# Tail of the gated MoE kernel: the last token group's second-expert load, shared-expert add and store split into two column halves

A Trainium2 kernel in raw Bass, reviewed for correctness before it was run.

## The reference

~~~python
import numpy as np
import jax
import jax.numpy as jnp
def _softmax(x, axis=-1):
    return jax.nn.softmax(x, axis=axis)
def _gelu(x):
    return jax.nn.gelu(x, approximate=True)
def _silu(x):
    return jax.nn.silu(x)
def _sigmoid(x):
    return jax.nn.sigmoid(x)
def _layernorm(x, axis=-1, eps=1e-05):
    m = jnp.mean(x, axis=axis, keepdims=True)
    v = jnp.var(x, axis=axis, keepdims=True)
    return (x - m) / jnp.sqrt(v + eps)
def _scatter_add(tgt, idx, src, axis=0):
    return tgt.at[idx].add(src)
def _segment_sum(src, seg, n):
    return jax.ops.segment_sum(src, seg, n)
kernel_name = 'mk_flamingo_gated_d1_seqx_r8_c4bdaf'
def setup_inputs(seed: int=0):
    np.random.seed(seed)
    _w = jnp.asarray
    def _rec_inputs():
        import jax
        import jax.numpy as jnp
        _rk = jax.random.key(seed)
        x = -0.0003929 + 0.9999 * jax.random.normal(jax.random.fold_in(_rk, 1), (64, 64, 128), jnp.float32)
        _lenS = 64 - jax.random.randint(jax.random.fold_in(_rk, 7), (64,), 0, max(1, 64 // 4) + 1, jnp.int32)
        _lenS2 = 64 - jax.random.randint(jax.random.fold_in(_rk, 8), (64,), 0, max(1, 64 // 4) + 1, jnp.int32)
        _ctx_1024P = jax.random.normal(jax.random.fold_in(_rk, 11), (64, 16, 128), jnp.float32)
        _ctx_1024c = jax.random.dirichlet(jax.random.fold_in(_rk, 511), 0.3 * jnp.ones((16,), jnp.float32), (64, 64))
        _ctx_1024t = jnp.einsum('bsk,bkd->bsd', _ctx_1024c, _ctx_1024P)
        _ctx_1024t = _ctx_1024t * jax.lax.rsqrt(jnp.mean(jnp.square(_ctx_1024t)) + 1e-12) * 0.953939
        ctx_1024 = 2.81802e-05 + 1.00001 * (_ctx_1024t + 0.3 * jax.random.normal(jax.random.fold_in(_rk, 611), (64, 64, 128), jnp.float32))
        _g = jax.random.normal(jax.random.fold_in(_rk, 9001), (2, 1), jnp.float32)
        _g = jnp.sign(_g) * jnp.maximum(jnp.abs(_g), 1.0) + (_g == 0) * 1.0
        g_xattn = _g[0]
        g_ffn = _g[1]
        return (x, ctx_1024, g_xattn, g_ffn)
    x, ctx_1024, g_xattn, g_ffn = _rec_inputs()
    def _L0_xattn_setup():
        import jax, jax.numpy as jnp
        import numpy as np
        B, L, D = (4, 512, 128)
        key = jax.random.key(seed)
        k1, k2 = jax.random.split(key)
        Q = jax.random.normal(k1, (B, L, D), dtype=jnp.float32)
        K = jax.random.normal(k2, (B, L, D), dtype=jnp.float32)
        return {'Q': Q, 'K': K}
    _L0_xattn_all = _L0_xattn_setup()
    _L0_xattn_in = {k: v for k, v in _L0_xattn_all.items() if k in ()}
    del _L0_xattn_all
    def _L0_ffn_setup():
        import jax, jax.numpy as jnp
        import numpy as np
        D_MODEL = 128
        N_EXPERTS = 8
        TOP_K = 2
        HIDDEN = 4 * D_MODEL
        key = jax.random.key(seed)
        ks = jax.random.split(key, 6)
        B, S = (2, 256)
        x = jax.random.normal(ks[0], (B, S, D_MODEL), dtype=jnp.float32)
        shared_w1 = jax.random.normal(ks[1], (HIDDEN, D_MODEL), dtype=jnp.float32) * 0.02
        shared_w2 = jax.random.normal(ks[2], (D_MODEL, HIDDEN), dtype=jnp.float32) * 0.02
        experts_w1 = jax.random.normal(ks[3], (N_EXPERTS, HIDDEN, D_MODEL), dtype=jnp.float32) * 0.02
        experts_w2 = jax.random.normal(ks[4], (N_EXPERTS, D_MODEL, HIDDEN), dtype=jnp.float32) * 0.02
        gate_w = jax.random.normal(ks[5], (N_EXPERTS, D_MODEL), dtype=jnp.float32) * 0.02
        return {'x': x, 'shared_w1': shared_w1, 'shared_w2': shared_w2, 'experts_w1': experts_w1, 'experts_w2': experts_w2, 'gate_w': gate_w}
    _L0_ffn_all = _L0_ffn_setup()
    _L0_ffn_in = {k: v for k, v in _L0_ffn_all.items() if k in ('shared_w1', 'shared_w2', 'experts_w1', 'experts_w2', 'gate_w')}
    del _L0_ffn_all
    return {'x': x, 'ctx_1024': ctx_1024, 'g_xattn': g_xattn, 'g_ffn': g_ffn, 'L0_ffn_shared_w1': _L0_ffn_in['shared_w1'], 'L0_ffn_shared_w2': _L0_ffn_in['shared_w2'], 'L0_ffn_experts_w1': _L0_ffn_in['experts_w1'], 'L0_ffn_experts_w2': _L0_ffn_in['experts_w2'], 'L0_ffn_gate_w': _L0_ffn_in['gate_w']}
def reference(x, ctx_1024, g_xattn, g_ffn, L0_ffn_shared_w1, L0_ffn_shared_w2, L0_ffn_experts_w1, L0_ffn_experts_w2, L0_ffn_gate_w):
    import jax
    import jax.numpy as jnp
    def _L0_xattn_ref(Q, K):
        import jax, jax.numpy as jnp
        import numpy as np
        B, L, D = (4, 512, 128)
        scores = jnp.einsum('btd,bsd->bts', K, K)
        Lq = Q.shape[1]
        mask = jnp.tril(jnp.ones((Lq, Lq), dtype=scores.dtype))
        scores = scores * mask[None, :, :]
        Q_proj = jnp.einsum('bts,bsd->btd', scores, Q)
        return Q + Q_proj
    def _L0_ffn_ref(x, shared_w1, shared_w2, experts_w1, experts_w2, gate_w):
        import jax, jax.numpy as jnp
        import numpy as np
        D_MODEL = 128
        N_EXPERTS = 8
        TOP_K = 2
        HIDDEN = 4 * D_MODEL
        B, S, D = x.shape
        T = B * S
        x_flat = x.reshape(T, D)
        shared = jnp.einsum('td,dh->th', x_flat, shared_w1.T)
        shared = jnp.einsum('th,hd->td', jax.nn.silu(shared), shared_w2.T)
        gate_logits = x_flat @ gate_w.T
        top_k_gates, top_k_idx = jax.lax.top_k(gate_logits, TOP_K)
        top_k_gates = jax.nn.softmax(top_k_gates, axis=1)
        gates = jnp.zeros((T, N_EXPERTS), dtype=x.dtype)
        gates = gates.at[jnp.arange(T)[:, None], top_k_idx].set(top_k_gates)
        h = jnp.einsum('td,ehd->teh', x_flat, experts_w1)
        expert_out = jnp.einsum('teh,edh->ted', jax.nn.silu(h), experts_w2)
        selected = jnp.einsum('ted,te->td', expert_out, gates)
        return (shared + selected).reshape(B, S, D)
    x = x + jnp.tanh(g_xattn[0]) * _L0_xattn_ref(_layernorm(x, axis=-1), ctx_1024)
    x = x + jnp.tanh(g_ffn[0]) * _L0_ffn_ref(_layernorm(x, axis=-1), L0_ffn_shared_w1, L0_ffn_shared_w2, L0_ffn_experts_w1, L0_ffn_experts_w2, L0_ffn_gate_w)
    return x
_drawn_inputs = setup_inputs
def setup_inputs(seed=0):
    import zlib
    import numpy as np
    out = dict(_drawn_inputs(seed))
    spreads = {}
    factors = {'L0_ffn_shared_w1': 24.876,
     'L0_ffn_shared_w2': 21.879,
     'L0_ffn_experts_w1': 32.011,
     'L0_ffn_experts_w2': 28.559,
     'L0_ffn_gate_w': 32.069}
    for name, (base, spread) in spreads.items():
        noise = np.random.default_rng([zlib.crc32(name.encode()), seed]).standard_normal(out[name].shape)
        drawn = base * np.exp(spread * noise) if base else spread * noise
        out[name] = jnp.asarray(drawn.astype(out[name].dtype))
    for name, factor in factors.items():
        out[name] = (out[name] * factor).astype(out[name].dtype)
    return out
~~~

## The kernel before

This version passed the check below.

Parts that the change does not touch are left out, as marked.

~~~python
import concourse.bass as bass
from concourse import mybir
from contextlib import ExitStack
def flamingo_gated_moe(nc, xP, ctxT, g_both, sw1T, sw2T, w1T, w2T, gateT, outP):
    f32 = mybir.dt.float32
    bf16 = mybir.dt.bfloat16
    i32 = mybir.dt.int32
    u32 = mybir.dt.uint32
    ALU = mybir.AluOpType
    ACT = mybir.ActivationFunctionType
    AX = mybir.AxisListType.X
    ds = bass.ds
    P = 128
    S = 64
    D = 128
    T = xP.shape[1]
    H = sw1T.shape[1]
    E = gateT.shape[1]
    K = 2
    TILES = T // P
    HC = H // P
    G = 4
    GROUPS = TILES // G
    GW = G * D
    EPS = 1e-5
    PARTS = 2
    GB = 4
    GC = 6
    STAGES = 3
    STAGE_TILES = (K * GB * G, (GROUPS - GB) * G, (GROUPS - GB) * G)
    FIRST_TILES = STAGE_TILES[0] + STAGE_TILES[1]
    KINDS = 4
    SEGMENTS = KINDS * E
    USED = (K * T + E * (P - 1)) // P
    def whole_pairs(tiles):
        return -(-(tiles * P - E * (2 * P - 1)) // (2 * P))
    PAIRS = whole_pairs(FIRST_TILES)
    FULL = 2 * PAIRS
    EARLY = 2 * whole_pairs(STAGE_TILES[0])
    FIRST_DONE = FIRST_TILES + E - 1
    GC_DONE = FIRST_DONE + (GC - GB) * G
    SPARE = USED - K * TILES
    P_SHIFT = P.bit_length() - 1
    PADS = E + SPARE
    REGION = T + P
    RANKED = 8
    ID, TOP, AT = D, D + 1, D + 1 + RANKED
    ROW = AT + RANKED
    X_RING = 12
    W_RING = 8
    Y_RING = 12
    H_SLOTS = 6
    SET = 4
    X_SETS = 3
    T_AHEAD = 6
    COMBINE_AT = FIRST_DONE + 3
    UNITS = 2 * HC
    UNTIL = (7, 14, 20, 27, 33, 40, 46, 52)
    LEAD = ((52, 54), (54, 56), (57, 58), (59, 60))
    LAST = GROUPS - 1
    sets = [range(max(0, a), min(USED, a + SET)) for a in range(FULL % SET - SET, USED, SET)]
    SETS = len(sets)
    set_of = {b: s for s, blocks in enumerate(sets) for b in blocks}
    set_from = {blocks[0]: s for s, blocks in enumerate(sets)}
    WEIGHTS = PAIRS + USED - FULL
# ... lines 66 to 71 left out
    UP_BANKS, Y_BANKS = ((1, 2), (1, 2, 5, 6)), ((3, 7), (3, 7, 4))
# ... lines 73 to 80 left out
    LOADS = ((0, 1), (1, 2), (2, 4), (4, 6), (6, 8))
    load_of = [next(i for i, (a, b) in enumerate(LOADS) if a <= g < b) for g in range(GROUPS)]
    stack = ExitStack()
    with stack:
        def sb(name, shape, dt=f32):
            return stack.enter_context(nc.sbuf_tensor(name, shape, dt))
        def sem(name):
            return stack.enter_context(nc.semaphore(name))
        x_dram = nc.dram_tensor("expert_rows", ((E + 1) * REGION, ROW), f32, kind="Internal").ap()
        y_dram = nc.dram_tensor("y_rows", (K * T + PADS * P, D), f32, kind="Internal").ap()
# ... lines 91 to 112 left out
        ones_s = sb("ones_s", [P, SEGMENTS])
        tanh_g = sb("tanh_g", [P, 2])
        stats = sb("stats", [P, 2, 2, G, 6])
        mv = sb("mv", [P, GROUPS + 3, 2, G, 2])
# ... lines 117 to 125 left out
        unused = sb("unused", [P, 2])
        q = sb("q", [P, 2, GW])
        scores = sb("scores", [P, 2, GW])
        sT = sb("sT", [P, 2, HC, GW])
        pick = sb("pick", [P, GROUPS, G, K, E])
        tally = sb("tally", [P, G + PARTS * E * (G + 1)], bf16)
# ... lines 132 to 160 left out
        is_second = sb("is_second", [P, USED])
        gap = sb("gap", [P, USED])
        side = sb("side", [P, USED])
        margin = sb("margin", [P, USED])
        half_g = sb("half_g", [P, 1])
        tanh_gap = sb("tanh_gap", [P, USED])
        gate = sb("gate", [P, USED])
        dest = sb("dest", [P, USED], i32)
        x_ring = sb("x_ring", [P, X_RING, ROW])
        xT = sb("xT", [D, X_SETS, SET * P])
        hT = sb("hT", [P, H_SLOTS, H])
        y = sb("y", [P, Y_RING, D])
        bank = [stack.enter_context(nc.psum_tensor(f"bank{i}", [P, 512], f32)) for i in range(8)]
        ps_s, ps_q, ps_n = bank[0], bank[1], bank[2]
        ps_logit, ps_pos = bank[3][:, 0:G * E], bank[3][:, G * E:(1 + PARTS) * G * E]
        ps_gc = bank[3][:, (1 + PARTS) * G * E:(1 + PARTS) * G * E + E]
        ps_early = bank[3][:, (1 + PARTS) * G * E + E:(1 + PARTS) * G * E + 2 * E]
        ps_so, ps_sup = [bank[4], bank[7]] * (GROUPS // 2), [bank[5], bank[6]]
        ps_last_sup, ps_last_so = [bank[1], bank[2], bank[5], bank[6]], bank[0]
        ps_x = bank[0]
        shared = kT
        second_rows = [nT[:, g * GW:(g + 1) * GW] for g in range(LAST)] + [q[:, 0]]
        consts_ready = sem("consts_ready")
        pool_steps = sem("pool_steps")
        g_in = sem("g_in")
        gT_in = sem("gT_in")
        x_in = [sem(f"x_in{i}") for i in range(len(LOADS))]
        ctx_in = [sem(f"ctx_in{i}") for i in range(len(LOADS))]
        sw_in = sem("sw_in")
        w2_in = sem("w2_in")
        tanh_done = sem("tanh_done")
        s_psum = sem("s_psum")
        scores_done = sem("scores_done")
        warm_ready = sem("warm_ready")
        stats1_part = sem("stats1_part")
        stats1_done = sem("stats1_done")
        shift1_done = sem("shift1_done")
# ... lines 198 to 221 left out
        padded_out = sem("padded_out")
        gap_done = sem("gap_done")
        gate_done = sem("gate_done")
        sup_psum = sem("sup_psum")
        sT_done = sem("sT_done")
        sdown_done = sem("sdown_done")
        shared_out = sem("shared_out")
        shared_done = sem("shared_done")
        x_loaded = [sem(f"x_loaded{j}") for j in range(X_RING)]
        scattered = [sem(f"scattered{j}") for j in range(Y_RING)]
        w1_in = [sem(f"w1_in{j}") for j in range(W_RING)]
        xT_psum = sem("xT_psum")
        xT_done = sem("xT_done")
        up_psum = sem("up_psum")
        hT_done = sem("hT_done")
        y_psum = sem("y_psum")
        y_done = sem("y_done")
        y_loaded = [[sem(f"y_loaded{k}_{g}") for g in range(GROUPS)] for k in range(K)]
        half_done = sem("half_done")
        out_done = sem("out_done")
        stored = sem("stored")
        def at_least(eng, semaphore, value):
            if value > 0:
                eng.wait_ge(semaphore, value)
        def last_of(s):
            return sets[s][-1] + 1
        def stage_of(g, k):
            return 0 if g < GB else 1 + k
        def ps_up(b):
            return bank[bank_of(b, UP_BANKS)]
        def ps_y(b):
            return bank[bank_of(b, Y_BANKS)][:, 0:D]
        def group(g):
            return slice(g * GW, (g + 1) * GW)
        def tile(g, t):
            return slice(g * GW + t * D, g * GW + (t + 1) * D)
        def in_range(g):
            return 0 <= g < GROUPS
        def first(g):
            return g, 1
        def second(g):
            return g + 2, 0
        def units_of(step):
            return range(UNTIL[step - 1] if step else 0, UNTIL[step])
        block = stack.enter_context(nc.Block())
        @block.sync
        def _(sp):
            for i, (a, b) in enumerate(LOADS):
                if i == 2:
                    sp.wait_ge(x_in[1], 16)
                sp.dma_start(xres[:, a * GW:b * GW], xP[:, a * GW:b * GW]).then_inc(x_in[i], 16)
                if i >= 2:
                    sp.dma_start(kT[:, a * GW:b * GW], ctxT[:, a * GW:b * GW]).then_inc(ctx_in[i], 16)
                if i == 2:
                    sp.dma_start(sw1[:, :], sw1T).then_inc(sw_in, 16)
                    sp.dma_start(sw2[:, :], sw2T).then_inc(sw_in, 16)
            for half in range(2):
                cols = slice(half * E * H // 2, (half + 1) * E * H // 2)
                sp.dma_start(w2[:, cols], w2T[:, cols]).then_inc(w2_in, 16)
            sp.wait_ge(consts_ready, 3)
            sp.dma_start(x_dram[E * REGION:E * REGION + SPARE * P, :].rearrange("(i p) d -> p i d", p=P), pad[:, E:, :]).then_inc(padded_out, 16)
# ... lines 283 to 306 left out
            def y_complete(until):
                for j in range(Y_RING):
                    sp.wait_ge(scattered[j], 16 * len(range(j, until, Y_RING)))
            def load_y(k, g):
                sp.dma_start(second_rows[g] if k else kT[:, group(g)], y_by_token[k][:, group(g)]).then_inc(y_loaded[k][g], 16)
            def store(g):
                sp.wait_ge(out_done, g + 1)
                sp.dma_start(outP[:, group(g)], xres[:, group(g)]).then_inc(stored, 16)
            for i in range(4):
                load_w1(i)
# ... lines 317 to 322 left out
            for b in range(USED):
# ... lines 324 to 333 left out
                        sp.wait_ge(padded_out, 16 * (E + 1))
                        sp.wait_ge(x_scattered[2], 16 * STAGE_TILES[2])
                    load_x(set_from[b] + X_SETS)
                if b == COMBINE_AT:
                    sp.wait_ge(shared_done, LAST)
                    y_complete(FIRST_DONE)
                if b >= COMBINE_AT:
                    for k, g in early_y[2 * (b - COMBINE_AT):2 * (b - COMBINE_AT + 1)]:
                        load_y(k, g)
                if 0 <= b - COMBINE_AT - 6 < GB:
                    store(b - COMBINE_AT - 6)
                if b == GC_DONE + 3:
                    y_complete(GC_DONE)
                    for g in range(GB, GC):
                        load_y(1, g)
            for g in range(GB, GC):
                store(g)
            y_complete(USED)
            for g in range(GC, GROUPS):
                load_y(1, g)
            for g in range(GC, GROUPS):
                store(g)
            sp.wait_ge(stored, 16 * GROUPS)
        @block.gpsimd
        def _(pool):
            step = [0]
            def chained(instruction):
                step[0] += 1
                instruction.then_inc(pool_steps, 1)
                pool.wait_ge(pool_steps, step[0])
            chained(pool.memset(minus_half[:, :], -0.5))
            chained(pool.memset(ident[:, :], 0.0))
            chained(pool.affine_select(out=ident[:, :], in_=ident[:, :], compare_op=ALU.not_equal, fill=1.0,
                                       base=0, pattern=[[-1, P]], channel_multiplier=1))
            chained(pool.memset(ident4[:, :, :], 0.0))
            chained(pool.affine_select(out=ident4[:, :, :], in_=ident4[:, :, :], compare_op=ALU.not_equal, fill=1.0,
                                       base=0, pattern=[[0, G], [-1, P]], channel_multiplier=1))
            chained(pool.memset(mask[:, :], 1.0))
            chained(pool.affine_select(out=mask[:, :], in_=mask[:, :], compare_op=ALU.is_ge, fill=0.0,
                                       base=0, pattern=[[1, P]], channel_multiplier=-1))
            chained(pool.affine_select(out=mask[:, S:P], in_=mask[:, S:P], compare_op=ALU.is_ge, fill=0.0,
                                       base=-S, pattern=[[0, P - S]], channel_multiplier=1))
            pool.memset(unused[:, 0:1], 0.0).then_inc(consts_ready, 1)
            def norm(slot_kind, done):
                slot, kind = slot_kind
                chained(pool.tensor_tensor(rstd[:, slot, kind], var_eps[:, slot, kind], minus_half[:, :], ALU.pow))
                pool.tensor_tensor(shift[:, slot, kind], neg_mean[:, slot, kind], rstd[:, slot, kind], ALU.mult).then_inc(done, 1)
            def norm1(g):
                pool.wait_ge(stats1_done, g + 1)
# ... lines 383 to 439 left out
            def scatter_y(b):
                j = b % Y_RING
                pool.wait_ge(y_done, b + 1)
                pool.indirect_dma_start(out=y_dram[:, :],
                                        out_offset=bass.IndirectOffsetOnAxis(ap=dest[:, b:b + 1], axis=0),
                                        in_=y[:, j], in_offset=None).then_inc(scattered[j], 16)
            for b in range(USED):
                scatter_y(b)
# ... lines 448 to 455 left out
        def _(act):
            act.dma_start(kT[:, 0:GW], ctxT[:, 0:GW]).then_inc(ctx_in[0], 16)
            act.dma_start(kT[:, GW:2 * GW], ctxT[:, GW:2 * GW]).then_inc(ctx_in[1], 16)
            act.dma_start(tanh_g[:, :], g_both).then_inc(g_in, 16)
            act.dma_start(gT[:, :], gateT).then_inc(gT_in, 16)
            act.preload_act_table(ACT.Silu)
# ... lines 462 to 480 left out
            def evacuate_nT(g):
                act.wait_ge(nT_psum, g + 1)
                act.activation(nT[:, group(g)], ps_n[:, :], ACT.Copy).then_inc(nT_done, 1)
            def after_units(some):
                for u in some:
                    g, j = divmod(u, UNITS)
                    if j % 2 == 0 and in_range(g):
                        i = HC * g + j // 2
                        act.wait_ge(sup_psum, i + 1)
                        at_least(act, sdown_done, g - 1)
                        act.activation(sT[:, g % 2, j // 2], ps_sup[i % 2][:, :], ACT.Silu).then_inc(sT_done, 1)
                    if j == UNITS - 1 and in_range(g - 1):
                        act.wait_ge(sdown_done, g)
                        act.activation(shared[:, group(g - 1)], ps_so[g - 1][:, :], ACT.Copy, scale=tanh_g[:, 1:2])\
                            .then_inc(shared_out, 1)
            centre_and_scale(0)
            act.wait_ge(g_in, 16)
            act.activation(tanh_g[:, :], tanh_g[:, :], ACT.Tanh).then_inc(tanh_done, 1)
            act.wait_ge(tanh_done, 1)
            act.activation(half_g[:, :], tanh_g[:, 1:2], ACT.Copy, scale=0.5).then_inc(tanh_done, 1)
            act.wait_ge(tanh_done, 2)
            centre_and_scale(1)
# ... lines 503 to 522 left out
            def set_gates(s):
                act.wait_ge(gap_done, s + 1)
                cols = slice(sets[s][0], last_of(s))
                act.activation(tanh_gap[:, cols], gap[:, cols], ACT.Tanh, scale=0.5).then_inc(gate_done, 1)
                act.wait_ge(gate_done, 2 * s + 1)
                act.activation(gate[:, cols], tanh_gap[:, cols], ACT.Identity, bias=half_g[:, :], scale=half_g[:, :])\
                    .then_inc(gate_done, 1)
            def silu(b):
# ... lines 531 to 533 left out
            def evacuate_y(b):
                act.wait_ge(y_psum, b + 1)
                at_least(act, scattered[b % Y_RING], 16 * (b // Y_RING))
                act.wait_ge(gate_done, 2 * (set_of[b] + 1))
                act.activation(y[:, b % Y_RING], ps_y(b), ACT.Copy, scale=gate[:, b:b + 1]).then_inc(y_done, 1)
            after_units(range(*LEAD[0]))
            after_units(range(*LEAD[1]))
            silu(0)
            after_units(range(*LEAD[2]))
            silu(1)
            after_units(range(*LEAD[3]))
            for b in range(USED):
                if b in set_from:
                    set_gates(set_from[b])
                after_units(units_before(b))
                for a in range(b + up_ahead(b - 1), min(b + up_ahead(b) + 1, USED)):
                    silu(a)
                evacuate_y(b)
            act.wait_ge(sdown_done, LAST - 1)
            for c in range(HC):
                act.wait_ge(sup_psum, HC * LAST + c + 1)
                act.activation(sT[:, LAST % 2, c], ps_last_sup[c][:, :], ACT.Silu).then_inc(sT_done, 1)
        @block.vector
        def _(dve):
            step = [0]
            def chained(instruction):
                step[0] += 1
                instruction.then_inc(route, 1)
                dve.wait_ge(route, step[0])
            def mean_variance(g, slot_kind, which, part_done):
                slot, kind = slot_kind
                for t in range(G):
                    dve.bn_stats(stats[:, which, g % 2, t, :], xres[:, tile(g, t)]).then_inc(part_done, 1)
                dve.wait_ge(part_done, G * (2 * g + 1))
                for t in range(G):
                    dve.bn_aggr(mv[:, slot, kind, t, :], stats[:, which, g % 2, t, :]).then_inc(part_done, 1)
                dve.wait_ge(part_done, G * (2 * g + 2))
            def for_power(slot_kind):
                slot, kind = slot_kind
                dve.tensor_scalar(neg_mean[:, slot, kind], mv[:, slot, kind, :, 0], -1.0, None, ALU.mult)
                return dve.tensor_scalar(var_eps[:, slot, kind], mv[:, slot, kind, :, 1], EPS, None, ALU.add)
            def statistics1(g):
                dve.wait_ge(x_in[load_of[g]], 16)
                mean_variance(g, first(g), 0, stats1_part)
            def norms(slots, kinds):
                out, var = rstd[:, slots, kinds], var_eps[:, slots, kinds]
                bits, sq = half_bits[:, :, kinds], square[:, :, kinds]
                chained(dve.tensor_scalar(var, mv[:, slots, kinds, :, 1], EPS, None, ALU.add))
                chained(dve.tensor_scalar(bits, var.bitcast(i32), 1, None, ALU.logical_shift_right))
                chained(dve.tensor_scalar(out.bitcast(i32), bits, -1.0, float(0x5f3759df), ALU.mult, ALU.add))
                for _ in range(3):
                    chained(dve.tensor_tensor(sq, out, out, ALU.mult))
                    chained(dve.scalar_tensor_tensor(out=sq, in0=sq, scalar=-0.5, in1=var, op0=ALU.mult, op1=ALU.mult))
                    chained(dve.scalar_tensor_tensor(out=out, in0=sq, scalar=1.5, in1=out, op0=ALU.add, op1=ALU.mult))
                return dve.scalar_tensor_tensor(out=shift[:, slots, kinds], in0=mv[:, slots, kinds, :, 0], scalar=-1.0,
                                                in1=out, op0=ALU.mult, op1=ALU.mult)
            def mask_scores(g):
                if g == 0:
# ... lines 592 to 594 left out
                dve.tensor_tensor(scores[:, g % 2].rearrange("p (t d) -> p t d", d=P),
                                  ps_s[:, :].rearrange("p (t d) -> p t d", d=P),
                                  mask[:, :].unsqueeze(1).to_broadcast([P, G, P]), ALU.mult).then_inc(scores_done, 1)
            def residual(g):
                if g == 0:
                    dve.wait_ge(tanh_done, 1)
                dve.wait_ge(attn_psum, g + 1)
                dve.scalar_tensor_tensor(out=xres[:, group(g)], in0=ps_q[:, :], scalar=tanh_g[:, 0:1],
                                         in1=xres[:, group(g)], op0=ALU.mult, op1=ALU.add).then_inc(x1_done, 1)
                dve.wait_ge(x1_done, g + 1)
                mean_variance(g, second(g), 1, stats2_part)
            def add_shared(g):
                dve.wait_ge(shared_out, g + 1)
                dve.tensor_tensor(xres[:, group(g)], xres[:, group(g)], shared[:, group(g)], ALU.add).then_inc(shared_done, 1)
            def choose(g):
                tiles = slice(g * G, (g + 1) * G)
                if g == 0:
                    dve.wait_ge(consts_ready, 2)
# ... lines 613 to 635 left out
            def place(g):
# ... lines 637 to 647 left out
                else:
                    dve.tensor_tensor(placed[:, :, :, :].rearrange("p t k e -> p t (k e)"),
                                      pick[:, g].rearrange("p t k e -> p t (k e)"), at, ALU.mult).then_inc(pos_read, 1)
                dve.wait_ge(pos_read, g + 1)
                if g < GB:
# ... lines 653 to 660 left out
            def place_second():
                chained(dve.tensor_tensor(offset_at[:, :, :], pick[:, GB:, :, 1, :].rearrange("p g t e -> p (g t) e"),
                                          count[:, 0:E].unsqueeze(1).to_broadcast([P, (GROUPS - GB) * G, E]), ALU.mult))
                chained(dve.tensor_reduce(offset[:, :], offset_at[:, :, :], AX, ALU.add))
                dve.tensor_tensor(slot[:, GB * G:, 1], second_at[:, :], offset[:, :], ALU.add).then_inc(slots_done, 1)
            def whole_blocks(segments, shift):
                chained(dve.tensor_scalar(rows_i[:, segments], rows_i[:, segments], shift, shift, ALU.logical_shift_right,
# ... lines 668 to 708 left out
            def region_ends():
# ... lines 710 to 712 left out
                chained(dve.tensor_tensor(until[:, total], count[:, 0:E], count[:, E:], ALU.add))
                dve.tensor_tensor(end_row[:, :], until[0:1, total], region_row[0:1, 0:E], ALU.add).then_inc(end_row_done, 1)
            def tables_rest():
                chained(dve.tensor_scalar(rows_i[:, E:], until[:, :], float(P - 1), None, ALU.add))
                whole_blocks(slice(E, SEGMENTS), P_SHIFT)
                chained(dve.tensor_tensor(length[:, E:], rows[:, E:], rows[:, 0:SEGMENTS - E], ALU.subtract))
                chained(dve.tensor_tensor(starts[:, E:SEGMENTS], region_row[:, :], rows[:, 0:SEGMENTS - E], ALU.add))
                chained(dve.tensor_tensor(gain[:, :], starts[:, 1:], starts[:, 0:SEGMENTS], ALU.subtract))
                chained(dve.tensor_tensor(gain[:, :], gain[:, :], length[:, :], ALU.subtract))
                chained(dve.tensor_tensor_scan(upto[:, :], ones_s[:, :], length[:, :], float(EARLY * P), ALU.mult, ALU.add))
                look_up(FULL, USED, SEGMENTS, base[0:1, :])
            dve.memset(warm[:, :], 0.0).then_inc(warm_ready, 1)
# ... lines 725 to 742 left out
            for s in range(GROUPS):
# ... lines 744 to 753 left out
                else:
                    if in_range(s + 2):
                        residual(s + 2)
                    if in_range(s + 1):
                        norms(slice(s + 3, s + 5), slice(0, 2) if in_range(s + 3) else slice(0, 1)).then_inc(pairs_done, 1)
                    choose(s)
                    if in_range(s + 3):
# ... lines 761 to 763 left out
                        tables_early()
            def evacuate_xT(s):
                blocks = len(sets[s])
                dve.wait_ge(xT_psum, s + 1)
                at_least(dve, up_psum, last_of(s - X_SETS) if s >= X_SETS else 0)
                dve.tensor_copy(xT[:, s % X_SETS, 0:blocks * P], ps_x[:, 0:blocks * P]).then_inc(xT_done, 1)
                cols = slice(sets[s][0], last_of(s))
                ring = slice(s % X_SETS * SET, s % X_SETS * SET + blocks)
                chained(dve.tensor_tensor(is_second[:, cols], x_ring[:, ring, AT + 1].bitcast(u32), expert_of[:, cols], ALU.is_equal))
                chained(dve.tensor_tensor(margin[:, cols], x_ring[:, ring, TOP], x_ring[:, ring, TOP + 1], ALU.subtract))
                chained(dve.scalar_tensor_tensor(out=dest[:, cols], in0=is_second[:, cols], scalar=float(T),
                                                 in1=x_ring[:, ring, ID], op0=ALU.mult, op1=ALU.add))
                chained(dve.tensor_scalar(side[:, cols], is_second[:, cols], -2.0, 1.0, ALU.mult, ALU.add))
                dve.tensor_tensor(gap[:, cols], side[:, cols], margin[:, cols], ALU.mult).then_inc(gap_done, 1)
            def add_first(g):
                dve.wait_ge(y_loaded[0][g], 16)
                dve.tensor_tensor(xres[:, group(g)], xres[:, group(g)], kT[:, group(g)], ALU.add).then_inc(half_done, 1)
            def add_second(g):
                dve.wait_ge(half_done, g + 1 + (g == LAST))
                dve.wait_ge(y_loaded[1][g], 16)
                dve.tensor_tensor(xres[:, group(g)], xres[:, group(g)], second_rows[g], ALU.add).then_inc(out_done, 1)
            for b in range(-T_AHEAD, USED):
                if b + T_AHEAD in set_from:
                    evacuate_xT(set_from[b + T_AHEAD])
                    if set_from[b + T_AHEAD] == 1:
                        count_rows()
                        early_rows()
                        tables_full()
                        place_second()
                        region_ends()
                    if set_from[b + T_AHEAD] == X_SETS:
                        tables_rest()
                    if 0 <= set_from[b + T_AHEAD] - 2 < LAST:
                        add_shared(set_from[b + T_AHEAD] - 2)
                if COMBINE_AT + 3 <= b < COMBINE_AT + 3 + GB:
                    add_first(b - COMBINE_AT - 3)
                    add_second(b - COMBINE_AT - 3)
            def add_last_shared():
                dve.wait_ge(sdown_done, GROUPS)
                dve.wait_ge(half_done, GROUPS)
                dve.scalar_tensor_tensor(out=xres[:, group(LAST)], in0=ps_last_so[:, :], scalar=tanh_g[:, 1:2],
                                         in1=xres[:, group(LAST)], op0=ALU.mult, op1=ALU.add).then_inc(half_done, 1)
            for g in range(GB, GROUPS):
                add_first(g)
            for g in range(GB, LAST):
                add_second(g)
            add_last_shared()
            add_second(LAST)
        @block.tensor
        def _(pe):
            def score(g):
                pe.wait_ge(ctx_in[load_of[g]], 16)
                if g == 0:
                    pe.wait_ge(consts_ready, 1)
                at_least(pe, scores_done, g)
                pe.matmul(ps_s[:, :], ident4[:, 0], ident4[:, :, :].rearrange("p t d -> p (t d)"), start=True, stop=False,
                          skip_group_check=True)
                for t in range(G):
                    k_t = kT[:, tile(g, t)]
                    last = pe.matmul(ps_s[:, t * P:(t + 1) * P], k_t, k_t, start=False, stop=(t == G - 1),
                                     skip_group_check=True)
                last.then_inc(s_psum, 1)
            def apply_scores(g):
                pe.wait_ge(scores_done, g + 1)
                at_least(pe, x1_done, g)
                for t in range(G):
                    pe.wait_ge(q_done, G * g + t + 1)
                    cols = slice(t * P, (t + 1) * P)
                    last = pe.matmul(ps_q[:, cols], scores[:, g % 2, cols], q[:, g % 2, cols], start=True, stop=True)
                last.then_inc(attn_psum, 1)
            def transpose_n(g):
                at_least(pe, nT_done, g)
                for t in range(G):
                    pe.wait_ge(n_done, G * g + t + 1)
                    last = pe.transpose(ps_n[:, t * P:(t + 1) * P], n[:, g * G + t, 0:D], ident[:, :])
                last.then_inc(nT_psum, 1)
            def logits(g):
                if g == 0:
# ... lines 842 to 844 left out
                for t in range(G):
                    last = pe.matmul(ps_logit[:, t * E:(t + 1) * E], nT[:, tile(g, t)], gT[:, :], start=True, stop=True)
                last.then_inc(logit_psum, 1)
            def positions(g):
                if g == 0:
# ... lines 850 to 855 left out
                share = region_share[:, :, :, :].rearrange("p a e t -> p (a e) t")[:, 0:apart]
                last = pe.matmul(out, ones[:, :], share, start=False, stop=True)
                if g == GB - 1:
                    last = pe.matmul(ps_early, ones[:, :], so_far[:, 0:E, G], start=True, stop=True)
                if g == GC - 1:
                    last = pe.matmul(ps_gc, ones[:, :], so_far[:, E:, G], start=True, stop=True)
                last.then_inc(pos_psum, 1)
            def counts():
                pe.wait_ge(pos_read, GROUPS)
                pe.matmul(ps_pos[:, 0:PARTS * E], ones[:, :], so_far[:, :, G], start=True, stop=True)\
                    .then_inc(count_psum, 1)
            def shared_units(some):
                for u in some:
                    g, j = divmod(u, UNITS)
                    if j % 2 == 0 and in_range(g):
                        i = HC * g + j // 2
                        if i == 0:
                            pe.wait_ge(sw_in, 32)
                        at_least(pe, sT_done, i - 1)
                        pe.matmul(ps_sup[i % 2][:, :], sw1[:, j // 2 * P:(j // 2 + 1) * P], nT[:, group(g)],
                                  start=True, stop=True).then_inc(sup_psum, 1)
                    if j % 2 == 1 and in_range(g - 1):
                        t = j // 2
                        cols = slice(t * P, (t + 1) * P)
                        pe.wait_ge(sT_done, HC * g)
                        at_least(pe, shared_out, g - 2)
                        for c in range(HC):
                            last = pe.matmul(ps_so[g - 1][:, cols], sT[:, (g - 1) % 2, c, cols], sw2[:, c * D:(c + 1) * D],
                                             start=(c == 0), stop=(c == HC - 1))
                        if t == G - 1:
                            last.then_inc(sdown_done, 1)
            def keep_warm(times):
                for _ in range(times):
# ... lines 889 to 925 left out
            def transpose_rows(s):
# ... lines 927 to 929 left out
                for i, b in enumerate(sets[s]):
# ... lines 931 to 933 left out
                    last = pe.transpose(ps_x[:, i * P:(i + 1) * P], x_ring[:, j, 0:D], ident[:, :])
                last.then_inc(xT_psum, 1)
            weight_reg = [pe.alloc_register(f"pe_weight{i}") for i in range(4)]
            def set_weights(b):
                pe.reg_load(weight_reg[b % 4], weight_at[0:1, b:b + 1])
            def up(b):
# ... lines 940 to 949 left out
                else:
                    pe.wait_ge(sT_done, HC * LAST)
                i = first_of(w) - sets[s][0]
                width = 2 * P if b < FULL else P
                for j in range(H // width):
                    c = (b % 2) * (HC // 2) + j if b < FULL else j
                    last = pe.matmul(ps_up(b)[:, j * width:(j + 1) * width],
                                     w1_ring[:, w % W_RING, c * P:(c + 1) * P],
                                     xT[:, s % X_SETS, i * P:i * P + width], start=True, stop=True)
                last.then_inc(up_psum, 1)
            def hidden(b, c):
                if b < FULL:
                    at = (c % (HC // 2)) * 2 * P + (b % 2) * P
                    return hT[:, (b - b % 2 + c // (HC // 2)) % H_SLOTS, at:at + P]
                return hT[:, b % H_SLOTS, c * P:(c + 1) * P]
            def down(b):
                at = pe.snap(weight_reg[b % 4], min_val=0, max_val=(E - 1) * H)
# ... lines 967 to 971 left out
                elif bank_of(b, Y_BANKS) == 7:
                    pe.wait_ge(shared_out, LAST - 1)
                else:
                    pe.wait_ge(shared_out, LAST)
                for c in range(HC):
                    last = pe.matmul(ps_y(b), hidden(b, c), w2[:, ds(at + c * D, D)],
                                     start=(c == 0), stop=(c == HC - 1))
                last.then_inc(y_psum, 1)
            pe.wait_ge(w2_in, 32)
            pe.wait_ge(tables_done, 1)
# ... lines 982 to 991 left out
            for b in range(USED):
                if set_from.get(b + T_AHEAD, 0) > 1:
                    transpose_rows(set_from[b + T_AHEAD])
                if b + 2 == EARLY:
                    pe.wait_ge(tables_done, 2)
                if b + 2 == FULL:
                    pe.wait_ge(tables_done, 3)
                if b + 2 < USED:
                    set_weights(b + 2)
                shared_units(units_before(b))
                for a in range(b + up_ahead(b - 1), min(b + up_ahead(b) + 1, USED)):
                    up(a)
                down(b)
            pe.wait_ge(hT_done, USED)
            for c in range(HC):
                pe.matmul(ps_last_sup[c][:, :], sw1[:, c * P:(c + 1) * P], nT[:, group(LAST)], start=True, stop=True)\
                    .then_inc(sup_psum, 1)
            pe.wait_ge(xT_done, SETS)
            pe.wait_ge(sT_done, HC * GROUPS)
            for t in range(G):
                cols = slice(t * P, (t + 1) * P)
                for c in range(HC):
                    last = pe.matmul(ps_last_so[:, cols], sT[:, LAST % 2, c, cols], sw2[:, c * D:(c + 1) * D],
                                     start=(c == 0), stop=(c == HC - 1))
            last.then_inc(sdown_done, 1)
def kernel(**inputs):
    import numpy as np
    import concourse.bacc as bacc
    from concourse.bass_utils import run_bass_kernel_spmd
    P = 128
    x = np.asarray(inputs["x"])
    B, S, D = x.shape
    T = B * S
    w1, w2 = np.asarray(inputs["L0_ffn_experts_w1"]), np.asarray(inputs["L0_ffn_experts_w2"])
    sw1, sw2 = np.asarray(inputs["L0_ffn_shared_w1"]), np.asarray(inputs["L0_ffn_shared_w2"])
    E, H, _ = w1.shape
    laid_out = {
        "xP": x.reshape(T // P, P, D).transpose(1, 0, 2).reshape(P, T),
        "ctxT": np.asarray(inputs["ctx_1024"]).reshape(T, D).T,
        "g_both": np.broadcast_to(np.stack([np.asarray(inputs["g_xattn"])[0], np.asarray(inputs["g_ffn"])[0]]), (P, 2)),
        "sw1T": sw1.T,
        "sw2T": sw2.reshape(D, H // P, P).transpose(2, 1, 0).reshape(P, H),
        "w1T": w1.transpose(2, 0, 1).reshape(D, E * H),
        "w2T": w2.reshape(E, D, H // P, P).transpose(3, 0, 2, 1).reshape(P, E * H),
# ... lines 1036 to 1039 left out
    for name, a in laid_out.items():
        a = np.ascontiguousarray(a)
        arrays[f"in_{name}"] = a
        args.append(nc.dram_tensor(f"in_{name}", a.shape, mybir.dt.from_np(a.dtype), kind="ExternalInput").ap())
    out = nc.dram_tensor("out", (P, T), mybir.dt.float32, kind="ExternalOutput").ap()
    flamingo_gated_moe(nc, *args, out)
    r = run_bass_kernel_spmd(nc, [arrays], core_ids=[0])
    return r.results[0]["out"].reshape(P, T // P, D).transpose(1, 0, 2).reshape(B, S, D)
~~~

## The change

The change shortens the end of the kernel, where the last 512-column group waits for its second-expert rows, its shared-expert output and its store. The group is cut into two 256-column halves. SP and ACT each load and store one half, and the shared down-projection writes one PSUM bank per half, so that VectorE can add the first half while TensorE still computes the second. The expert rows are now added before the shared output, and the down-projection starts as each SiLU chunk arrives.

~~~diff
--- before.py
+++ after.py
@@ -175,9 +175,9 @@
         ps_logit, ps_pos = bank[3][:, 0:G * E], bank[3][:, G * E:(1 + PARTS) * G * E]
         ps_gc = bank[3][:, (1 + PARTS) * G * E:(1 + PARTS) * G * E + E]
         ps_early = bank[3][:, (1 + PARTS) * G * E + E:(1 + PARTS) * G * E + 2 * E]
         ps_so, ps_sup = [bank[4], bank[7]] * (GROUPS // 2), [bank[5], bank[6]]
-        ps_last_sup, ps_last_so = [bank[1], bank[2], bank[5], bank[6]], bank[0]
+        ps_last_sup, ps_last_so = [bank[1], bank[2], bank[5], bank[6]], [bank[0], bank[1]]
         ps_x = bank[0]
         shared = kT
         second_rows = [nT[:, g * GW:(g + 1) * GW] for g in range(LAST)] + [q[:, 0]]
         consts_ready = sem("consts_ready")
@@ -236,8 +236,10 @@
         hT_done = sem("hT_done")
         y_psum = sem("y_psum")
         y_done = sem("y_done")
         y_loaded = [[sem(f"y_loaded{k}_{g}") for g in range(GROUPS)] for k in range(K)]
+        last_y_loaded = [sem(f"last_y_loaded{half}") for half in range(2)]
+        last_added = sem("last_added")
         half_done = sem("half_done")
         out_done = sem("out_done")
         stored = sem("stored")
         def at_least(eng, semaphore, value):
@@ -254,8 +256,12 @@
         def group(g):
             return slice(g * GW, (g + 1) * GW)
         def tile(g, t):
             return slice(g * GW + t * D, g * GW + (t + 1) * D)
+        def half_cols(half):
+            return slice(half * GW // 2, (half + 1) * GW // 2)
+        def last_cols(half):
+            return slice(LAST * GW + half * GW // 2, LAST * GW + (half + 1) * GW // 2)
         def in_range(g):
             return 0 <= g < GROUPS
         def first(g):
             return g, 1
@@ -348,13 +354,16 @@
                         load_y(1, g)
             for g in range(GB, GC):
                 store(g)
             y_complete(USED)
-            for g in range(GC, GROUPS):
+            sp.dma_start(second_rows[LAST][:, half_cols(0)], y_by_token[1][:, last_cols(0)]).then_inc(last_y_loaded[0], 16)
+            for g in range(GC, LAST):
                 load_y(1, g)
-            for g in range(GC, GROUPS):
+            for g in range(GC, LAST):
                 store(g)
-            sp.wait_ge(stored, 16 * GROUPS)
+            sp.wait_ge(last_added, 2)
+            sp.dma_start(outP[:, last_cols(1)], xres[:, last_cols(1)]).then_inc(stored, 16)
+            sp.wait_ge(stored, 16 * (GROUPS + 1))
         @block.gpsimd
         def _(pool):
             step = [0]
             def chained(instruction):
@@ -552,8 +561,13 @@
             act.wait_ge(sdown_done, LAST - 1)
             for c in range(HC):
                 act.wait_ge(sup_psum, HC * LAST + c + 1)
                 act.activation(sT[:, LAST % 2, c], ps_last_sup[c][:, :], ACT.Silu).then_inc(sT_done, 1)
+            for j in range(Y_RING):
+                act.wait_ge(scattered[j], 16 * len(range(j, USED, Y_RING)))
+            act.dma_start(second_rows[LAST][:, half_cols(1)], y_by_token[1][:, last_cols(1)]).then_inc(last_y_loaded[1], 16)
+            act.wait_ge(last_added, 1)
+            act.dma_start(outP[:, last_cols(0)], xres[:, last_cols(0)]).then_inc(stored, 16)
         @block.vector
         def _(dve):
             step = [0]
             def chained(instruction):
@@ -778,9 +792,9 @@
             def add_first(g):
                 dve.wait_ge(y_loaded[0][g], 16)
                 dve.tensor_tensor(xres[:, group(g)], xres[:, group(g)], kT[:, group(g)], ALU.add).then_inc(half_done, 1)
             def add_second(g):
-                dve.wait_ge(half_done, g + 1 + (g == LAST))
+                dve.wait_ge(half_done, g + 1)
                 dve.wait_ge(y_loaded[1][g], 16)
                 dve.tensor_tensor(xres[:, group(g)], xres[:, group(g)], second_rows[g], ALU.add).then_inc(out_done, 1)
             for b in range(-T_AHEAD, USED):
                 if b + T_AHEAD in set_from:
@@ -797,19 +811,28 @@
                         add_shared(set_from[b + T_AHEAD] - 2)
                 if COMBINE_AT + 3 <= b < COMBINE_AT + 3 + GB:
                     add_first(b - COMBINE_AT - 3)
                     add_second(b - COMBINE_AT - 3)
-            def add_last_shared():
-                dve.wait_ge(sdown_done, GROUPS)
-                dve.wait_ge(half_done, GROUPS)
-                dve.scalar_tensor_tensor(out=xres[:, group(LAST)], in0=ps_last_so[:, :], scalar=tanh_g[:, 1:2],
-                                         in1=xres[:, group(LAST)], op0=ALU.mult, op1=ALU.add).then_inc(half_done, 1)
+            def add_last_half(half):
+                cols = last_cols(half)
+                dve.wait_ge(last_y_loaded[half], 16)
+                dve.wait_ge(half_done, GROUPS + half)
+                dve.tensor_tensor(xres[:, cols], xres[:, cols], second_rows[LAST][:, half_cols(half)], ALU.add)\
+                    .then_inc(half_done, 1)
+            def add_last_shared(half):
+                cols = last_cols(half)
+                dve.wait_ge(half_done, GROUPS + 1 + half)
+                dve.wait_ge(sdown_done, LAST + half)
+                dve.scalar_tensor_tensor(out=xres[:, cols], in0=ps_last_so[half][:, half_cols(half)], scalar=tanh_g[:, 1:2],
+                                         in1=xres[:, cols], op0=ALU.mult, op1=ALU.add).then_inc(last_added, 1)
             for g in range(GB, GROUPS):
                 add_first(g)
             for g in range(GB, LAST):
                 add_second(g)
-            add_last_shared()
-            add_second(LAST)
+            add_last_half(0)
+            add_last_half(1)
+            add_last_shared(0)
+            add_last_shared(1)
         @block.tensor
         def _(pe):
             def score(g):
                 pe.wait_ge(ctx_in[load_of[g]], 16)
@@ -1006,15 +1029,18 @@
             for c in range(HC):
                 pe.matmul(ps_last_sup[c][:, :], sw1[:, c * P:(c + 1) * P], nT[:, group(LAST)], start=True, stop=True)\
                     .then_inc(sup_psum, 1)
             pe.wait_ge(xT_done, SETS)
-            pe.wait_ge(sT_done, HC * GROUPS)
             for t in range(G):
+                half = t // (G // 2)
                 cols = slice(t * P, (t + 1) * P)
                 for c in range(HC):
-                    last = pe.matmul(ps_last_so[:, cols], sT[:, LAST % 2, c, cols], sw2[:, c * D:(c + 1) * D],
+                    if t == 0:
+                        pe.wait_ge(sT_done, HC * LAST + c + 1)
+                    last = pe.matmul(ps_last_so[half][:, cols], sT[:, LAST % 2, c, cols], sw2[:, c * D:(c + 1) * D],
                                      start=(c == 0), stop=(c == HC - 1))
-            last.then_inc(sdown_done, 1)
+                if t % (G // 2) == G // 2 - 1:
+                    last.then_inc(sdown_done, 1)
 def kernel(**inputs):
     import numpy as np
     import concourse.bacc as bacc
     from concourse.bass_utils import run_bass_kernel_spmd
~~~

## The check

The check is the build for the chip, then a run in the instruction-level simulator with its race detector on. The run must end, and the outputs must be finite and agree with the reference within bounds. The ways it can end:

A. it passes
B. a data race: two accesses to the same memory (SBUF, PSUM or DRAM) that nothing orders, a PSUM bank conflict among them
C. a semaphore race: a wait that different increments can meet, or an increment or clear that is not ordered with a wait and can change what the wait sees
D. deadlock or hang: instructions wait on each other for ever, whether the build finds the cycle, the simulator stops, or the run times out
E. NaN or inf turns up in an output or on the way
F. wrong values: finite, but they differ from the reference by more than the check allows
G. a read of memory that was never written or still holds another tile's data, or an access out of bounds
H. the build refuses the kernel: no space, an operand or instruction that the hardware rules do not allow, or a check of the builder such as low-precision accumulation
I. the chip stops the program with an error

## The review, before the run

Sizes: T = 4096, GROUPS = 8, LAST = 7, G = 4, HC = 4, GW = 512, so a half is 256 columns, or two tiles.

**PSUM banks of the last shared output (`ps_last_so`, banks 0 and 1).** TensorE writes them and VectorE reads them in `add_last_shared(half)`. The only direct edge is `dve.wait_ge(sdown_done, LAST + half)`, so the count must be worked out.

- `shared_units` increments `sdown_done` once per group, at `t == G - 1`, for `g - 1` = 0..6. ACT confirms the numbering: before it evacuates group g-1 it runs `act.wait_ge(sdown_done, g)`. Group 6 therefore brings the count to 7.
- The old tail added one increment, and VectorE waited for `GROUPS` = 8. That agrees.
- The new tail adds two increments, after t = 1 and t = 3. Half 0 is announced by 8 and half 1 by 9.
- The new waits are 7 for half 0 and 8 for half 1. Each is one short. Group 6 already satisfies the first, and half 0's completion satisfies the second.

Could another chain cover this? Before `add_last_shared(0)`, VectorE has passed `last_y_loaded[0]`, `last_y_loaded[1]` and `half_done` 9.

- The loads follow the `scattered` waits, which follow `y_done` and the last `down(b)`.
- ACT's load also follows ACT's `sup_psum` waits up to 32.
- All of these are earlier in TensorE's program than the final `pe.matmul(ps_last_so[half][:, cols], ...)`. TensorE still has to wait for `sT_done` and run 16 matmuls.
- Nothing VectorE waits on follows the matmuls of the half it reads. `half_done` is incremented only by VectorE.

So VectorE's read of bank 0 columns 0:256 is unordered with TensorE's writes there. Its read of bank 1 columns 256:512 is ordered only after half 0. The scatter and load may make VectorE late, but lateness is not an ordering. If the two overlap, they meet in one bank and quadrant, which the Trainium skill's PSUM page describes as a collision. This place deserves the least trust.

**Bank 1 reused as output after serving as `ps_last_sup[0]`.** Half 1 starts at t = 2. By then TensorE has passed `sT_done` 32 in the t = 0 loop, so ACT has finished all four reads. Safe.

**Bank 0 after `ps_x`.** `pe.wait_ge(xT_done, SETS)` remains in place. Safe.

**`sT` chunks.** For t = 0, chunk c waits for `HC * LAST + c + 1` = 29..32, and later tiles run after 32. Safe. ACT's overwrite of slot 1 is held by `sdown_done` 6, when group 5 is done. Safe.

**`half_done`.** Eight `add_first` calls give 8. `add_last_half` waits for 8 and then 9, and raises the count to 9 and then 10. `add_last_shared` waits for 9 and then 10. Every read-modify-write of `xres` is ordered.

**`out_done` and stores.** Groups 0..6 give 7, and `store(6)` needs 7. `stored` receives 7 group stores plus 2 half stores, which is 9 × 16 = 144 and equals `16 * (GROUPS + 1)`. `last_added` 1 releases ACT's store of half 0 and 2 releases SP's store of half 1. Both are sound.

**Loads into `q[:, 0]`.** Both issuing engines wait for every scatter: SP through `y_complete(USED)` and ACT through the same totals. Each half has its own semaphore and disjoint columns. Safe.

**Deadlock.** ACT finishes its SiLUs before it waits on all the scatters, and Pool's scatters depend on earlier `y_done`. No cycle was found.

**Shapes and build.** `half_cols` and `last_cols` are both 256 wide, and `ps_last_so[half][:, half_cols(half)]` matches tiles 0,1 and 2,3. Three more semaphores are a small addition. Each accumulation group finishes before the next one starts in its bank.

**Numerics.** Only the order of the additions changes. Banks 0 and 1 hold old finite data, so an early read would give wrong values rather than NaN.

Chances: A 4%, B 87%, C 2%, D 1%, E 1%, F 3%, G 1%, H 1%, I 0%.

Forecast: B

## The result

The version failed with a data race.

~~~text
PsumBankConflict: PSUM bank conflict (core 0): DVE READ(bank0) and the earlier PE WRITE(bank0) both use PSUM bank 0, partitions 0-31, and nothing orders them: the earlier instruction is PE instruction #914 and engine DVE is only synchronized with PE instructions through #906. Two engines may not access one 2048-byte PSUM bank within the same 32-partition quadrant at the same time, reads included and whether or not their bytes overlap (here partitions 0-127 on PE and 0-127 on DVE): the bank is one single-ported RAM per partition and the hardware does not arbitrate. On trn2 the NEFF runs to completion and NRT reports TRAINIUM_NC_ERROR_TYPE_PSUM_COLLISION (NRT_EXEC_COMPLETED_WITH_ERR, code 1004), a colliding read can return corrupted data and a colliding Activation or DVE write is mostly dropped; measured for every pairing of a PE write, an Activation read or write and a DVE read or write in one block, clean across quadrants and across banks. Order the two with a semaphore wait, or put them on different banks. (neuron-cc's scheduler fences such pairs, in a pass concourse does not run; Tile serializes the accesses to each PSUM bank.)
Prior Instruction I-6823 :  PE Matmult out=[dt.float32@bank0_set+128:[[512, 128], [1, 128]]] in=[dt.float32@sw2_set+384:[[512, 128], [1, 128]], dt.float32@sT_set+3712:[[4096, 128], [1, 128]]] start_tensor_calc=False stop_tensor_calc=True tile_size=(128, 128) tile_position=(0, 0)  update:S[sdown_done]++1
Current Instruction I-3470 : DVE TensorScalarPtr wait:S[sdown_done]>=7 out=[dt.float32@xres_set+3584:[[4096, 128], [1, 256]]] in=[dt.float32@bank0_set:[[512, 128], [1, 256]], dt.float32@tanh_g_set+1:[[2, 128], [1, 1]], dt.float32@xres_set+3584:[[4096, 128], [1, 256]]] op0=AluOpType.mult reverse0=False op1=AluOpType.add reverse1=False apply_transpose=False is_tensor_scalar_addr=False is_scalar_tensor_tensor=True is_tensor_tensor_scan=False negate_second_output=False  update:S[last_added]++1
~~~

## The repair

A later version passed the same check. Against the failing version:

~~~diff
--- before.py
+++ after.py
@@ -815,19 +815,19 @@
             def add_last_half(half):
                 cols = last_cols(half)
                 dve.wait_ge(last_y_loaded[half], 16)
                 dve.wait_ge(half_done, GROUPS + half)
                 dve.tensor_tensor(xres[:, cols], xres[:, cols], second_rows[LAST][:, half_cols(half)], ALU.add)\
                     .then_inc(half_done, 1)
             def add_last_shared(half):
                 cols = last_cols(half)
                 dve.wait_ge(half_done, GROUPS + 1 + half)
-                dve.wait_ge(sdown_done, LAST + half)
+                dve.wait_ge(sdown_done, GROUPS + half)
                 dve.scalar_tensor_tensor(out=xres[:, cols], in0=ps_last_so[half][:, half_cols(half)], scalar=tanh_g[:, 1:2],
                                          in1=xres[:, cols], op0=ALU.mult, op1=ALU.add).then_inc(last_added, 1)
             for g in range(GB, GROUPS):
                 add_first(g)
             for g in range(GB, LAST):
                 add_second(g)
             add_last_half(0)
             add_last_half(1)
             add_last_shared(0)
~~~

## Why

**The fault.** The tail now signals the last group's shared output twice, but the waits count as if there were one signal fewer in front of them. VectorE's new wait is:

`dve.wait_ge(sdown_done, LAST + half)`

LAST is 7, so half 0 waits for 7 and half 1 for 8.

**The increments.**
- `shared_units` raises `sdown_done` once for each of groups 0 to 6, at `if t == G - 1`, which gives 7 before the tail. Some of the code that schedules these units is left out above. The earlier version confirms the number: it passed with one tail increment and `dve.wait_ge(sdown_done, GROUPS)`, which is 8.
- The new tail adds one increment after t = 1 and one after t = 3, through `if t % (G // 2) == G // 2 - 1:`. Half 0 is therefore announced by 8, and half 1 by 9.

Both waits are one short. Group 6 satisfies the wait for half 0 before any tail matmul has run. Half 0's own completion satisfies the wait for half 1.

**How the message arises.**
- The DVE instruction carries `wait:S[sdown_done]>=7` and writes `xres_set+3584`, which is 7 × 512, for 256 columns. That is `add_last_shared(0)`.
- The PE instruction reads `sT_set+3712` = 2048 + 3 × 512 + 128, which is slot 1, c = 3, t = 1. It reads `sw2_set+384` (c = 3), writes `bank0_set+128` and increments `sdown_done`. It is the last matmul of half 0, the one VectorE should have waited for.
- DVE is "only synchronized with PE instructions through #906", and the matmul is #914. The difference of 8 equals the eight matmuls of t = 0 and t = 1, if each counts as one instruction and the waits between them count as none.
- On that count #906 comes just before the first of them. This fits the remaining chain: `last_y_loaded[1]` follows ACT's load, which follows ACT's waits on the last `sup_psum` increments. That chain ends before the down-projection.

The wait on `half_done` orders VectorE's own updates of `xres` but adds no ordering against the tail matmuls, because only VectorE increments it.

**The repair.** One line changes: `LAST + half` becomes `GROUPS + half`, that is 8 and 9. Each half's read now waits for the increment attached to the last matmul of that half. PE executes its matmuls in order, so all writes to that half's bank come before the read. This is a cure: the missing ordering now exists. While VectorE reads bank 0, TensorE may still write bank 1, which is a different bank.

The rest of the change stays as it was: the split loads and stores, `last_added`, the per-chunk `sT_done` waits and the reordered additions. None of it caused the report. The per-half banks let the overlap be legal, but they could not replace the wait.

**Not settled.** The run stopped at half 0. The same fault in half 1, a wait of 8 for data announced by 9, follows from the arithmetic but was not reported. The tool saw the PE write first, so nothing shows that this run would have computed wrong values.

## On a chip

Yes, it could do harm. If VectorE's read overlaps TensorE's writes in the same bank and quadrant, the Trainium skill's page "PSUM — Partial Sum Buffer" gives a `PSUM_COLLISION` error with status 1004 and possibly corrupted reads; a read before the writes would add the bank's old contents, scaled by `tanh_g`, to `xres`. Whether the two meet on a chip depends on the timing of the scatters and loads, and no chip run is shown.

## The review in hindsight

The review was right, and the deciding step was counting `sdown_done` instead of trusting `LAST + half`: "Group 6 therefore brings the count to 7", then "The new waits are 7 for half 0 and 8 for half 1. Each is one short." It fixed the meaning of each value from two independent places, ACT's `act.wait_ge(sdown_done, g)` and the old tail's wait for `GROUPS`.

It then asked whether another chain could cover the gap. It followed `last_y_loaded` through ACT's `sup_psum` waits and found that the chain stops before the final matmuls. The tool's #906 against #914 agrees with that. The review also kept lateness apart from ordering, which mattered because VectorE really is held up by the scatters and loads. No real flaw shows.

## What to carry to other kernels

When one completion signal is split into several, recount every wait on that semaphore: write down the value before the split, the value each new increment brings, and the value each reader needs. A wait that an earlier increment already satisfies does not order the reader after the later write, even if other waits make the reader late. Putting the pieces in separate PSUM banks allows one engine to read while another writes, but each read must still be ordered after the last write into the bank that it reads.
